# A change to a kernel

A Trainium2 kernel in raw Bass. Each change is traced through the code before it is run; then its result is given, and at the end why.

## The inputs

From the reference program:

~~~python
kernel_name = 'mk_seq_postln_d2_jaxref_r8_6ba805'
~~~

The reference program's inputs, by name, type and shape:

~~~text
L0_attn_inputs: float32 [16, 256, 128]
L0_attn_ln1_g: float32 [128]
L0_attn_ln1_b: float32 [128]
L0_attn_ln2_g: float32 [128]
L0_attn_ln2_b: float32 [128]
L0_attn_tm_mix_k: float32 [128]
L0_attn_tm_mix_v: float32 [128]
L0_attn_tm_mix_r: float32 [128]
L0_attn_tm_Wk: float32 [128, 128]
L0_attn_tm_Wv: float32 [128, 128]
L0_attn_tm_Wr: float32 [128, 128]
L0_attn_time_decay: float32 [128]
L0_attn_time_first: float32 [128]
L0_attn_Wo: float32 [128, 128]
L0_attn_cm_mix_k: float32 [128]
L0_attn_cm_mix_r: float32 [128]
L0_attn_cm_Wk: float32 [128, 512]
L0_attn_cm_Wv: float32 [512, 128]
L0_attn_cm_Wr: float32 [128, 128]
L0_ffn_router_w: float32 [128, 8]
L0_ffn_router_b: float32 [8]
L0_ffn_w1: float32 [8, 128, 1024]
L0_ffn_b1: float32 [8, 1024]
L0_ffn_w2: float32 [8, 512, 128]
L0_ffn_b2: float32 [8, 128]
L1_attn_W_qkv: float32 [128, 384]
L1_attn_qn_w: float32 [128]
L1_attn_kn_w: float32 [128]
L1_attn_W_out: float32 [128, 128]
L1_attn_b_out: float32 [128]
L1_ffn_gamma_x: float32 [128]
L1_ffn_gamma_slot: float32 [128]
L1_ffn_slot_embeds: float32 [8, 64, 128]
L1_ffn_w1: float32 [128, 512]
L1_ffn_w2: float32 [512, 128]
~~~

## The kernel

This version passes the check below. Parts that the changes do not touch are left out, as marked.

~~~python
from contextlib import ExitStack
import concourse.bass as bass
from concourse import mybir
ALU = mybir.AluOpType
ACT = mybir.ActivationFunctionType
F32 = mybir.dt.float32
BF16 = mybir.dt.bfloat16
I32 = mybir.dt.int32
AX = mybir.AxisListType.X
P = 128
U = 2
C_IDENT, C_UPPER, C_BLOCK, C_HEADS = 0, 128, 256, 384
C_FIRST, C_TILE, C_COUNT, C_RESET, C_DIAG, C_END = 400, 408, 448, 480, 736, 752
(V_G1, V_B1, V_G2, V_B2, V_MK, V_MV, V_MR, V_CK, V_CR, V_DECAY, V_FIRST, V_QN, V_N) = range(13)
R_KN, R_BOUT, R_GX, R_GS, R_N = range(5)
class Chain:
    def __init__(self, eng, sem, turn=0, per_turn=0):
        self.eng, self.sem, self.turn, self.per_turn, self.n = eng, sem, turn, per_turn, 0
    def step(self, ins):
        ins.then_inc(self.sem, 1)
        self.n += 1
        return self.n
    def wait(self, n=None):
        n = self.n if n is None else n
        self.eng.wait_ge(self.sem, self.turn * self.per_turn + n if self.per_turn else n)
    def close(self):
        assert self.n == self.per_turn, f"per_turn should be {self.n}"
def settle(eng, sem, value, passed):
    eng.wait_ge(sem, value)
    eng.sem_inc(passed, 1)
def two_layer_kernel(nc, x_in, vecs_in, rows_in, consts_in, w, out):
    SEQ, T, D = x_in.shape
    NT = T // P
    TILES = SEQ * NT
# ... lines 35 to 37 left out
    E, _, GLU = w["w1"].shape
# ... lines 39 to 41 left out
    HEADS = C_FIRST - C_HEADS
    DH = D // HEADS
    SLOTS = w["slots"].shape[0]
    SC = SLOTS // P
    N129 = D + 1
# ... lines 47 to 52 left out
    with ctx:
# ... lines 54 to 57 left out
        def sem(name, scope=ctx):
            made = scope.enter_context(nc.semaphore(name))
            if scope is rwkv_sems:
                used_semaphores.append(made)
            if scope is expert_sems:
                expert_semaphores.append(made)
            return made
        def pair(name, scope=ctx):
            return [sem(f"{name}{u}", scope) for u in range(U)]
        def sb(name, shape, dt=F32, scope=ctx):
            return scope.enter_context(nc.sbuf_tensor(name, shape, dt))
        banks = ctx.enter_context(nc.psum_tensor("banks", [P, 8, 512], F32))
        def bank(u, k, lo=0, hi=512):
            return banks[:, 4 * u + k, lo:hi]
        consts = sb("consts", [P, C_END])
        vecs = sb("vecs", [P, V_N])
        rows = sb("rows", [P, R_N, D])
        router_b = sb("router_b", [P, E])
        ident = consts[:, C_IDENT:C_IDENT + P]
        ones_bf = sb("ones_bf", [P, P], BF16)
        eps = sb("eps", [P, 3, NT])
        EPS_LN, EPS_TM, EPS_RMS = 0, 1, 2
        neg_half = sb("neg_half", [P, 4])
# ... lines 81 to 86 left out
        w_qkv = sb("w_qkv", [P, 3 * D])
        w_out = sb("w_out", [P, D])
# ... lines 89 to 94 stand in the diff
        tile_expert = sb("tile_expert", [P, XTILES], I32)
        consts_in_sem = sem("consts_loaded")
        rows_in_sem = sem("rows_loaded")
# ... lines 98 to 103 stand in the diff
        parts_sem = sem("bias_parts_stored")
        biases_sem = sem("biases_loaded")
# ... lines 106 to 184 left out
        def bufs(name, shape, dt=F32, scope=rw):
            return [sb(f"{name}{u}", shape, dt, scope) for u in range(U)]
# ... lines 187 to 227 left out
            def place(s):
                return s + 2, s + 1, s, s - 1
# ... lines 230 to 237 left out
        with nc.Block() as block:
            @block.sync
            def _(sp):
                def step(parts, n, m, c, r):
# ... lines 242 to 251 left out
                    if parts == "NM":
                        sp.wait_ge(zero_made, 1)
                        sp.dma_start(sorted_x.rearrange("(t p) d -> p t d", p=P),
                                     zeros[:, :].unsqueeze(1).to_broadcast([P, XTILES, D])).then_inc(zeroed_sem, 16)
                    if parts == "NMC":
                        sp.dma_start(w1[:, :, :], w["w1"].rearrange("e p f -> p e f")).then_inc(expert_w_sem, 16)
                        sp.dma_start(w2[:, :, :, :], w["w2"].rearrange("e (c p) d -> p e c d", p=P)
                                     ).then_inc(expert_w_sem, 16)
                        sp.dma_start(w_qkv[:, :], w["W_qkv"]).then_inc(layer1_w_sem, 16)
                        sp.dma_start(w_out[:, :], w["W_out"]).then_inc(layer1_w_sem, 16)
# ... lines 262 to 267 stand in the diff
            @block.tensor
            def _(pe):
                def turn(dst, src, done):
                    for j in range(NT):
                        last = pe.transpose(dst[:, j * P:(j + 1) * P], src[:, j, :], ident)
                    last.then_inc(done, 1)
# ... lines 274 to 405 left out
                def to_rstd(p, k, e, t, u):
                    mean_var, rstd = norms[k]
                    pool.wait_ge(R[f"var{k}"][u], t * NT + NT)
                    p.step(pool.tensor_tensor(rstd[u][:, :], mean_var[u][:, :, 1], eps[:, e, :], ALU.add))
                    p.wait()
                    pool.tensor_tensor(rstd[u][:, :], rstd[u][:, :], neg_half[:, 0:NT], ALU.pow
                                       ).then_inc(R[f"rstd{k}"][u], 1)
# ... lines 413 to 574 left out
        place = sb("place", [P, TILES, E], scope=route)
# ... lines 576 to 646 left out
        def bufs(name, shape, dt=F32, scope=ex):
            return [sb(f"{name}{u}", shape, dt, scope) for u in range(U)]
# ... lines 649 to 682 left out
                def step(parts, s):
                    for u in range(U):
                        if "T" in parts:
                            sp.wait_ge(xg_turned[u], s + 3)
                            sp.dma_start(xg[u][:, :], sorted_x[bass.ds(((s + 2) * U + u) * P, P), :]
                                         ).then_inc(xg_loaded[u], 16)
                    for u in range(U):
                        if "S" in parts:
                            sp.wait_ge(y_rows_ready[u], s + 2)
                            sp.dma_start(sorted_y[bass.ds((s * U + u) * P, P), :], y_rows[u][:, :]
                                         ).then_inc(y_stored[u], 16)
# ... lines 694 to 787 left out
        def bufs(name, shape, dt=F32, scope=l1):
            return [sb(f"{name}{u}", shape, dt, scope) for u in range(U)]
        slot_sq = sb("slot_sq", [P, SC, 2], scope=l1)
        slot_cols = sb("slot_cols", [P, SLOTS], scope=l1)
        square_junk = sb("square_junk", [P, D], scope=l1)
        y_idx = bufs("y_idx", [P, NT], I32)
        y_got = bufs("y_got", [P, NT, D])
# ... lines 795 to 801 stand in the diff
        rstd_e = bufs("rstd_e", [P, NT])
        qk_squares = bufs("qk_squares", [P, NT, 2 * D])
        x_kept = bufs("x_kept", [P, NT, D])
        summed_b = bufs("summed_b", [P, NT, D])
        moments_b = bufs("moments_b", [P, NT, 6])
        mean_var_b = bufs("mean_var_b", [P, NT, 2])
        rstd_b = bufs("rstd_b", [P, NT])
# ... lines 809 to 815 stand in the diff
        q_cols = bufs("q_cols", [P, T])
        k_rows = bufs("k_rows", [P, NT, D])
        v_rows = bufs("v_rows", [P, NT, N129])
        kv_heads = bufs("kv_heads", [P, D + HEADS])
        norm_inv = bufs("norm_inv", [P, NT, HEADS])
# ... lines 821 to 828 stand in the diff
        token_peak = bufs("token_peak", [P, NT], BF16)
        slot_shift = bufs("slot_shift", [SC, SC, P], BF16)
        token_shift = bufs("token_shift", [NT, NT, P], BF16)
        dispatch = bufs("dispatch", [P, NT, SLOTS])
        combine = bufs("combine", [P, SC, T])
        slot_inv = bufs("slot_inv", [P, SC])
        slots_n = bufs("slots_n", [P, SC, D])
        slots_cols = bufs("slots_cols", [P, SLOTS])
        act_cols = bufs("act_cols", [P, HC, SLOTS])
        processed = bufs("processed", [P, SC, N129])
        out_inv = bufs("out_inv", [P, NT])
        final = bufs("final", [P, NT, D])
# ... lines 841 to 848 left out
        wout_read = sem("wout_read", l1)
# ... lines 850 to 852 left out
        pool_a, pool_b, pool_e = pair("pool_a", l1), pair("pool_b", l1), pair("pool_e", l1)
        vec_e = pair("vec_e", l1)
# ... lines 855 to 881 stand in the diff
        def by_slot(s):
            return banks[:, 2 + s // 2, (s % 2) * T:(s % 2 + 1) * T]
        peak_turned = banks[:, 5, 0:P // 2].bitcast(BF16)
        token_turned = banks[:, 4, 0:P // 2].bitcast(BF16)
        with nc.Block() as block:
# ... lines 887 to 894 stand in the diff
                pipeline(sp, step)
                for u in range(U):
                    sp.wait_ge(S["final_stored"][u], 16 + 16 * TURNS)
            @block.tensor
            def _(pe):
                def turn(dst, src, u, done):
                    for j in range(NT):
                        last = pe.transpose(dst[:, j * P:(j + 1) * P], src[u][:, j, 0:D], ident)
                    last.then_inc(S[done][u], 1)
                def step(at, parts):
# ... lines 905 to 908 left out
                    def hidden_chunks(chunks):
                        for c in chunks:
                            if c >= 2:
                                pe.wait_ge(S["gelu_ready"][ub], nb * HC + c - 1)
                            pe.matmul(banks[:, 6 + c % 2, :], ffn_w1[:, c * P:(c + 1) * P], slots_cols[ub][:, :],
                                      start=True, stop=True).then_inc(S["hid_ready"][ub], 1)
                    def process(slots):
                        for s in slots:
                            for c in range(HC):
# ... lines 918 to 923 stand in the diff
                        for j in range(NT):
# ... lines 925 to 949 stand in the diff
                        pe.wait_ge(S["v_rows_ready"][ua], na + 1)
                        turn(banks[:, 0, :], q_rows, ua, "q_turned")
                        for j in range(NT):
# ... lines 953 to 967 stand in the diff
                            last = pe.matmul(banks[:, 4 + j, :], ones_bf[0:SC, :],
# ... lines 969 to 998 stand in the diff
                            for s in range(SC):
                                last = pe.matmul(banks[:, 7, j * N129:(j + 1) * N129],
# ... lines 1001 to 1030 stand in the diff
                last.then_inc(slot_turned, 1)
                pe.wait_ge(slot_cols_ready, 1)
# ... lines 1033 to 1035 left out
            def _(act):
# ... lines 1037 to 1043 left out
                def step(at, parts):
                    a, f, b = "A" in parts, "F" in parts, "B" in parts
                    ua, na = at(1)
                    uf, nf = at(0)
                    ub, nb = at(-1)
                    def gelus(chunks):
                        for c in chunks:
# ... lines 1051 to 1099 stand in the diff
                for u in range(U):
                    pool.memset(v_rows[u][:, :, D:D + 1], 1.0).then_inc(ones_set, 1)
                    pool.memset(xn[u][:, :, D:D + 1], 1.0).then_inc(ones_set, 1)
                    pool.memset(processed[u][:, :, D:D + 1], 1.0).then_inc(ones_set, 1)
# ... lines 1104 to 1110 left out
                def gather(u, n):
                    settle(pool, S["idx_ready"][u], n + 1, pool_passed)
                    for j in range(NT):
                        pool.indirect_dma_start(y_got[u][:, j, :], None, sorted_y,
# ... lines 1115 to 1127 stand in the diff
                        c.step(pool.tensor_scalar(qk_rms[ua][:, :], qk_sq[ua][:, :], 1.0 / D, 1e-6,
                                                  ALU.mult, ALU.add))
                        c.wait()
# ... lines 1131 to 1136 left out
                    if "F" in parts:
                        u, n = at(0)
                        pool.wait_ge(S["xc_ready"][u], n * NT + NT)
# ... lines 1140 to 1167 stand in the diff
            @block.vector
            def _(dve):
# ... lines 1170 to 1172 left out
                p.wait()
                dve.sem_inc(mix_read, 1)
                dve.sem_inc(wout_read, 1)
                for u in range(U):
                    dve.sem_inc(S["final_stored"][u], 16)
                    dve.sem_inc(S["mix_added"][u], 1)
                def stats_of(c, src, moments, mean_var, done):
                    for j in range(NT):
                        c.step(dve.bn_stats(moments[:, j, :], src[:, j, :]))
# ... lines 1182 to 1191 stand in the diff
                    a, f, b = "A" in parts, "F" in parts, "B" in parts
                    ua, na = at(1)
                    uf, nf = at(0)
                    ub, nb = at(-1)
# ... lines 1196 to 1209 left out
                    if a:
                        dve.wait_ge(S["qk_squared"][ua], na + 1)
# ... lines 1212 to 1217 stand in the diff
                            dve.tensor_scalar(q_rows[ua][:, j, :], banks[:, j, 0:D], qk_rms[ua][:, j:j + 1],
                                              None, ALU.mult).then_inc(S["q_rows_ready"][ua], 1)
                        for j in range(NT):
                            ca.step(dve.scalar_tensor_tensor(k_rows[ua][:, j, :], banks[:, j, D:2 * D],
                                                             qk_rms[ua][:, NT + j:NT + j + 1], rows[:, R_KN, :],
                                                             ALU.mult, ALU.mult))
                        ca.wait()
# ... lines 1225 to 1255 stand in the diff
                        ca.wait()
                        ca.step(dve.reciprocal(norm_inv[ua][:, :, :], norm_inv[ua][:, :, :]))
                        ca.wait()
                        dve.tensor_tensor(att[ua][:, :, :].rearrange("p j (h d) -> p j h d", d=DH),
# ... lines 1260 to 1278 stand in the diff
                        ca.step(dve.tensor_tensor(summed[ua][:, :, :], xb_bias[ua][:, :, :],
                                                  banks[:, 1, 0:T].rearrange("p (j d) -> p j d", d=D), ALU.add))
# ... lines 1281 to 1286 stand in the diff
                        dve.wait_ge(S["kept"][ub], nb + 1)
                        cb.step(dve.reciprocal(out_inv[ub][:, :], o[:, :, D]))
                        cb.wait()
# ... lines 1290 to 1292 left out
                            cb.step(last)
# ... lines 1294 to 1326 stand in the diff
            "L0_attn_tm_mix_v", "L0_attn_tm_mix_r", "L0_attn_cm_mix_k", "L0_attn_cm_mix_r",
            "L0_attn_time_decay", "L0_attn_time_first", "L1_attn_qn_w"]
_ROWS = ["L1_attn_kn_w", "L1_attn_b_out", "L1_ffn_gamma_x", "L1_ffn_gamma_slot"]
# ... lines 1330 to 1360 left out
    rows = give("rows_dram", _np.stack([_np.asarray(inputs[n]) for n in _ROWS], axis=0))
    consts = give("consts_dram", _constants(_np))
# ... lines 1363 to 1370 left out
~~~

## The check

Each version is built for the chip and then run in the instruction-level simulator with its race detector on. The run must end, and the outputs must be finite and agree with the reference within bounds. A version can fail by a data race, a semaphore race, a deadlock, NaN or inf, wrong values, a read of memory that it has not written, or a refusal by the build. The simulator fills memory that was never written with NaN and refuses most reads of bytes that still belong to an earlier tile.

## Change 1, to the kernel above

~~~diff
--- before.py
+++ after.py
@@ -89,6 +89,7 @@
         ffn_w1 = sb("ffn_w1", [P, HID])
         ffn_w2 = sb("ffn_w2", [P, HC, D])
         slot_rows = sb("slot_rows", [P, SC, D])
+        gx_col = sb("gx_col", [P, 1])
         xa = sb("xa", [P, TILES, D])
         logits = sb("logits", [P, TILES, E])
         slot_of = sb("slot_of", [P, TILES], I32)
@@ -98,6 +99,7 @@
         rwkv_w_sem = sem("rwkv_weights_loaded")
         expert_w_sem = sem("expert_weights_loaded")
         layer1_w_sem = sem("layer1_weights_loaded")
+        gx_sem = sem("gamma_x_loaded")
         zeroed_sem = sem("sorted_x_zeroed")
         vec_passed = sem("vec_passed")
         pool_passed = sem("pool_passed")
@@ -262,6 +264,7 @@
                         sp.dma_start(ffn_w1[:, :], w["ffn_w1"]).then_inc(layer1_w_sem, 16)
                         sp.dma_start(ffn_w2[:, :, :], w["ffn_w2"].rearrange("(c p) d -> p c d", p=P)).then_inc(layer1_w_sem, 16)
                         sp.dma_start(slot_rows[:, :, :], w["slots"].rearrange("(c p) d -> p c d", p=P)).then_inc(layer1_w_sem, 16)
+                        sp.dma_start(gx_col[:, :], rows_in[R_GX:R_GX + 1, :].rearrange("o d -> d o")).then_inc(gx_sem, 16)
                 pipeline(sp, step)
                 sp.wait_ge(parts_sem, 16)
                 sp.dma_start(biases[:, :], bias_parts).then_inc(biases_sem, 16)
@@ -795,7 +798,8 @@
         summed = bufs("summed", [P, NT, D])
         moments = bufs("moments_a", [P, NT, 6])
         mean_var = bufs("mean_var_a", [P, NT, 2])
-        rstd = bufs("rstd_a", [P, NT])
+        rstd = bufs("rstd_a", [P, 2 * NT])
+        var_eps = bufs("var_eps", [P, 2 * NT])
         summed_e = bufs("summed_e", [P, NT, D])
         moments_e = bufs("moments_e", [P, NT, 6])
         mean_var_e = bufs("mean_var_e", [P, NT, 2])
@@ -809,7 +813,6 @@
         xb = bufs("xb", [P, NT, D])
         xb_bias = bufs("xb_bias", [P, NT, D])
         cols = bufs("cols", [P, T])
-        junk = bufs("junk", [P, D])
         qk_sq = bufs("qk_sq", [P, 2 * NT])
         qk_rms = bufs("qk_rms", [P, 2 * NT])
         q_rows = bufs("q_rows", [P, NT, D])
@@ -821,8 +824,6 @@
         att = bufs("att", [P, NT, D])
         att_cols = bufs("att_cols", [P, T])
         xc = bufs("xc", [P, NT, D])
-        xc_sq = bufs("xc_sq", [P, NT])
-        xc_rms = bufs("xc_rms", [P, NT])
         xn = bufs("xn", [P, NT, N129])
         xn_cols = bufs("xn_cols", [P, T])
         slot_peak = bufs("slot_peak", [P, SC], BF16)
@@ -855,27 +856,28 @@
         names = """idx_ready y_gathered var_a rstd_a var_b rstd_b var_e rstd_e qk_squared kept mix_added xb_ready xb_bias_ready xb_turned xb_cols_ready
             qk_ready qk_sq_ready qk_rms_ready q_rows_ready k_rows_ready v_rows_ready
             q_turned q_cols_ready kv_sum_ready kv_heads_ready att_ready att_rows_ready att_turned
-            att_cols_ready wout_ready xc_ready xc_sq_ready xc_rms_ready xn_ready xn_turned
+            att_cols_ready wout_ready xc_ready xn_ready xn_turned
             xn_cols_ready by_slot_ready slot_peak_ready slot_peak_turned slot_shift_ready
             by_token_ready token_peak_ready by_token_shifted dispatch_ready token_peak_turned
             token_shift_ready by_slot_shifted combine_ready slots_ready slots_n_ready slots_turned
             slots_cols_ready hid_ready gelu_ready proc_ready processed_ready mix_ready
             final_ready final_stored""".split()
         S = {n: pair(n, l1) for n in names}
-        STEPS_LOOPED = 2 * ((SEQ - 4) // 2)
-        last_looped = STEPS_LOOPED
+        STEPS_LOOPED = 2 * ((SEQ - 5) // 2)
+        last_looped = STEPS_LOOPED + 1
+        STAGES = (("G", 3), ("E", 2), ("A", 1), ("F", 0), ("B", -1), ("C", -2))
         def pipeline(eng, step):
             def place(turn, k):
                 return k % 2, turn + k // 2
-            for s in range(-3, 1):
+            for s in range(-3, 2):
                 step(lambda k, s=s: place(0, s + k), live(s))
             with eng.Fori(0, STEPS_LOOPED // 2) as i:
-                for s in (1, 2):
-                    step(lambda k, s=s: place(i, s + k), "GEAFB")
-            for s in range(last_looped + 1, SEQ + 1):
+                for s in (2, 3):
+                    step(lambda k, s=s: place(i, s + k), "GEAFBC")
+            for s in range(last_looped + 1, SEQ + 2):
                 step(lambda k, s=s: place(0, s + k), live(s))
         def live(s):
-            return "".join(part for part, k in (("G", 3), ("E", 2), ("A", 1), ("F", 0), ("B", -1)) if 0 <= s + k < SEQ)
+            return "".join(part for part, k in STAGES if 0 <= s + k < SEQ)
         def tile_of(u, n):
             return bass.ds((n * 2 + u) * NT, NT)
         LT, L = banks[:, 2:4, :], banks[:, 4:6, :]
@@ -887,8 +889,8 @@
             @block.sync
             def _(sp):
                 def step(at, parts):
-                    if "B" in parts:
-                        u, n = at(-1)
+                    if "C" in parts:
+                        u, n = at(-2)
                         sp.wait_ge(S["final_ready"][u], n * NT + NT)
                         sp.dma_start(out_rows[bass.ds(n * 2 + u, 1)].squeeze(0), final[u][:, :, :]
                                      ).then_inc(S["final_stored"][u], 16)
@@ -918,6 +920,11 @@
                                 last = pe.matmul(banks[:, 6, s * D:(s + 1) * D], act_cols[ub][:, c, s * P:(s + 1) * P],
                                                  ffn_w2[:, c, :], start=(c == 0), stop=(c == HC - 1))
                         return last
+                    if f:
+                        pe.wait_ge(S["xn_ready"][uf], nf * NT + NT)
+                        if b:
+                            pe.wait_ge(S["slots_n_ready"][ub], nb + 1)
+                        turn(banks[:, 4, :], xn, uf, "xn_turned")
                     if a:
                         pe.wait_ge(S["xb_cols_ready"][ua], na + 1)
                         pe.wait_ge(wout_read, na * 2 + ua + 1)
@@ -925,25 +932,29 @@
                             last = pe.matmul(banks[:, j, 0:3 * D], cols[ua][:, j * P:(j + 1) * P], w_qkv[:, :],
                                              start=True, stop=True)
                         last.then_inc(S["qk_ready"][ua], 1)
+                    if b:
+                        pe.wait_ge(S["slots_n_ready"][ub], nb + 1)
+                        for s in range(SC):
+                            last = pe.transpose(banks[:, 6, s * P:(s + 1) * P], slots_n[ub][:, s, :], ident)
+                        last.then_inc(S["slots_turned"][ub], 1)
                     if f:
-                        pe.wait_ge(S["xn_ready"][uf], nf * NT + NT)
-                        turn(banks[:, 4, :], xn, uf, "xn_turned")
+                        pe.wait_ge(S["xn_cols_ready"][uf], nf + 1)
+                        if b:
+                            pe.wait_ge(S["combine_ready"][ub], nb + 1)
+                        for s in range(SC):
+                            last = pe.matmul(by_slot(s), slot_cols[:, s * P:(s + 1) * P], xn_cols[uf][:, :],
+                                             start=(s % 2 == 0), stop=False, skip_group_check=True)
+                        last.then_inc(S["by_slot_ready"][uf], 1)
                     if b:
                         pe.wait_ge(S["slots_cols_ready"][ub], nb + 1)
                         pe.wait_ge(mix_read, nb * 2 + ub + 1)
                         hidden_chunks((0, 1))
                     if f:
-                        pe.wait_ge(S["xn_cols_ready"][uf], nf + 1)
-                        for s in range(SC):
-                            last = pe.matmul(by_slot(s), slot_cols[:, s * P:(s + 1) * P], xn_cols[uf][:, :],
-                                             start=(s % 2 == 0), stop=False, skip_group_check=True)
-                        last.then_inc(S["by_slot_ready"][uf], 1)
-                    if b:
-                        hidden_chunks((2, 3))
-                    if f:
                         pe.wait_ge(S["slot_peak_ready"][uf], nf + 1)
                         pe.transpose(peak_turned[0:SC, :], slot_peak[uf][:, :], ident_bf[:, :]
                                      ).then_inc(S["slot_peak_turned"][uf], 1)
+                    if b:
+                        hidden_chunks((2,))
                     if a:
                         pe.wait_ge(S["q_rows_ready"][ua], na * NT + NT)
                         pe.wait_ge(S["k_rows_ready"][ua], na + 1)
@@ -953,15 +964,37 @@
                             last = pe.matmul(banks[:, 1, 0:N129], k_rows[ua][:, j, :], v_rows[ua][:, j, :],
                                              start=(j == 0), stop=(j == NT - 1))
                         last.then_inc(S["kv_sum_ready"][ua], 1)
+                    if b:
+                        hidden_chunks((3,))
+                    if a:
+                        pe.wait_ge(S["q_cols_ready"][ua], na + 1)
+                        pe.wait_ge(S["kv_heads_ready"][ua], na * 2 + 2)
+                        for j in range(NT):
+                            last = pe.matmul(banks[:, 1, j * (D + HEADS):(j + 1) * (D + HEADS)],
+                                             q_cols[ua][:, j * P:(j + 1) * P], kv_heads[ua][:, :],
+                                             start=True, stop=True)
+                        last.then_inc(S["att_ready"][ua], 1)
                     if f:
                         pe.wait_ge(S["slot_shift_ready"][uf], nf + 1)
                         for j in range(NT):
                             last = pe.matmul(banks[:, 4 + j, :], xn_cols[uf][:, j * P:(j + 1) * P], slot_cols[:, :],
                                              start=True, stop=False, skip_group_check=True)
                         last.then_inc(S["by_token_ready"][uf], 1)
+                    if a:
+                        pe.wait_ge(S["att_rows_ready"][ua], na + 1)
+                        turn(banks[:, 0, :], att, ua, "att_turned")
                     if b:
                         pe.wait_ge(S["gelu_ready"][ub], nb * HC + HC)
-                        process((0, 1))
+                        process((0,))
+                    if a:
+                        pe.wait_ge(S["att_cols_ready"][ua], na + 1)
+                        for j in range(NT):
+                            last = pe.matmul(banks[:, 1, j * D:(j + 1) * D],
+                                             att_cols[ua][:, j * P:(j + 1) * P], w_out[:, :],
+                                             start=True, stop=True)
+                        last.then_inc(S["wout_ready"][ua], 1)
+                    if b:
+                        process((1,))
                     if f:
                         pe.wait_ge(S["token_peak_ready"][uf], nf + 1)
                         for j in range(NT):
@@ -969,30 +1002,28 @@
                                              slot_shift[uf][:, :, :].rearrange("c s p -> c (s p)"),
                                              start=False, stop=True, skip_group_check=True)
                         last.then_inc(S["by_token_shifted"][uf], 1)
-                    if a:
-                        pe.wait_ge(S["q_cols_ready"][ua], na + 1)
-                        pe.wait_ge(S["kv_heads_ready"][ua], na * 2 + 2)
-                        for j in range(NT):
-                            last = pe.matmul(banks[:, 1, j * (D + HEADS):(j + 1) * (D + HEADS)],
-                                             q_cols[ua][:, j * P:(j + 1) * P], kv_heads[ua][:, :],
-                                             start=True, stop=True)
-                        last.then_inc(S["att_ready"][ua], 1)
                     if b:
                         process((2, 3)).then_inc(S["proc_ready"][ub], 1)
+                    ue, ne = at(2)
+                    if "E" in parts:
+                        pe.wait_ge(S["xb_ready"][ue], ne * NT + NT)
+                        turn(banks[:, 0, :], xb, ue, "xb_turned")
                     if f:
                         pe.wait_ge(S["dispatch_ready"][uf], nf * NT + NT)
                         pe.transpose(token_turned[0:NT, :], token_peak[uf][:, :], ident_bf[:, :]
                                      ).then_inc(S["token_peak_turned"][uf], 1)
-                    if a:
-                        pe.wait_ge(S["att_rows_ready"][ua], na + 1)
-                        turn(banks[:, 0, :], att, ua, "att_turned")
-                    if a:
-                        pe.wait_ge(S["att_cols_ready"][ua], na + 1)
-                        for j in range(NT):
-                            last = pe.matmul(banks[:, 1, j * D:(j + 1) * D],
-                                             att_cols[ua][:, j * P:(j + 1) * P], w_out[:, :],
-                                             start=True, stop=True)
-                        last.then_inc(S["wout_ready"][ua], 1)
+                        for s in range(SC):
+                            dst = banks[:, 4 + s // 2, P + (s % 2) * N129:P + (s % 2 + 1) * N129]
+                            for j in range(NT):
+                                last = pe.matmul(dst, dispatch[uf][:, j, s * P:(s + 1) * P], xn[uf][:, j, :],
+                                                 start=(j == 0), stop=(j == NT - 1))
+                        last.then_inc(S["slots_ready"][uf], 1)
+                        pe.wait_ge(S["token_shift_ready"][uf], nf + 1)
+                        shift = token_shift[uf][:, :, :].rearrange("c j p -> c (j p)")
+                        for s in range(SC):
+                            last = pe.matmul(by_slot(s), ones_bf[0:NT, :], shift,
+                                             start=False, stop=True, skip_group_check=True)
+                        last.then_inc(S["by_slot_shifted"][uf], 1)
                     if b:
                         pe.wait_ge(S["processed_ready"][ub], nb + 1)
                         for j in range(NT):
@@ -1001,30 +1032,6 @@
                                                  combine[ub][:, s, j * P:(j + 1) * P], processed[ub][:, s, :],
                                                  start=(s == 0), stop=(s == SC - 1))
                         last.then_inc(S["mix_ready"][ub], 1)
-                    if f:
-                        pe.wait_ge(S["token_shift_ready"][uf], nf + 1)
-                        shift = token_shift[uf][:, :, :].rearrange("c j p -> c (j p)")
-                        for s in range(SC):
-                            last = pe.matmul(by_slot(s), ones_bf[0:NT, :], shift,
-                                             start=False, stop=True, skip_group_check=True)
-                        last.then_inc(S["by_slot_shifted"][uf], 1)
-                    if f:
-                        for s in range(SC):
-                            dst = banks[:, 4 + s // 2, P + (s % 2) * N129:P + (s % 2 + 1) * N129]
-                            for j in range(NT):
-                                last = pe.matmul(dst, dispatch[uf][:, j, s * P:(s + 1) * P], xn[uf][:, j, :],
-                                                 start=(j == 0), stop=(j == NT - 1))
-                        last.then_inc(S["slots_ready"][uf], 1)
-                    ue, ne = at(2)
-                    if "E" in parts:
-                        pe.wait_ge(S["xb_ready"][ue], ne * NT + NT)
-                        turn(banks[:, 0, :], xb, ue, "xb_turned")
-                    if f:
-                        pe.wait_ge(S["slots_n_ready"][uf], nf + 1)
-                        pe.wait_ge(S["combine_ready"][uf], nf + 1)
-                        for s in range(SC):
-                            last = pe.transpose(banks[:, 2, s * P:(s + 1) * P], slots_n[uf][:, s, :], ident)
-                        last.then_inc(S["slots_turned"][uf], 1)
                 pe.wait_ge(slot_rows_ready, SC)
                 for s in range(SC):
                     last = pe.transpose(banks[:, 0, s * P:(s + 1) * P], slot_rows[:, s, :], ident)
@@ -1051,49 +1058,44 @@
                             act.wait_ge(S["hid_ready"][ub], nb * HC + c + 1)
                             act.activation(act_cols[ub][:, c, :], banks[:, 6 + c % 2, :], ACT.Gelu
                                            ).then_inc(S["gelu_ready"][ub], 1)
+                    if f:
+                        act.wait_ge(S["xn_turned"][uf], nf + 1)
+                        act.activation(xn_cols[uf][:, :], banks[:, 4, 0:T], ACT.Identity, scale=gx_col[:, 0:1]
+                                       ).then_inc(S["xn_cols_ready"][uf], 1)
                     if a:
                         act.wait_ge(S["qk_ready"][ua], na + 1)
+                        act.activation(qk_squares[ua][:, :, :], banks[:, 0:2, 0:2 * D], ACT.Square
+                                       ).then_inc(S["qk_squared"][ua], 1)
                         act.activation(v_rows[ua][:, :, 0:D], banks[:, 0:2, 2 * D:3 * D], ACT.Copy
                                        ).then_inc(S["v_rows_ready"][ua], 1)
-                        act.activation(qk_squares[ua][:, :, :], banks[:, 0:2, 0:2 * D], ACT.Square
-                                       ).then_inc(S["qk_squared"][ua], 1)
-                    if f:
-                        act.wait_ge(S["xn_turned"][uf], nf + 1)
-                        act.activation(xn_cols[uf][:, :], banks[:, 4, 0:T], ACT.Copy).then_inc(S["xn_cols_ready"][uf], 1)
                     if b:
-                        gelus((0, 1))
-                    if b:
-                        gelus((2, 3))
+                        act.wait_ge(S["slots_turned"][ub], nb + 1)
+                        act.activation(slots_cols[ub][:, :], banks[:, 6, :], ACT.Identity, scale=gx_col[:, 0:1]
+                                       ).then_inc(S["slots_cols_ready"][ub], 1)
+                        gelus((0, 1, 2))
                     if a:
                         act.wait_ge(S["q_turned"][ua], na + 1)
                         act.activation(q_cols[ua][:, :], banks[:, 0, 0:T], ACT.Relu, scale=vec(V_QN)
                                        ).then_inc(S["q_cols_ready"][ua], 1)
+                    if b:
+                        gelus((3,))
+                    if a:
+                        act.wait_ge(S["att_turned"][ua], na + 1)
+                        act.activation(att_cols[ua][:, :], banks[:, 0, 0:T], ACT.Copy).then_inc(S["att_cols_ready"][ua], 1)
                     if f:
                         act.wait_ge(S["by_token_shifted"][uf], nf + 1)
                         for j in range(NT):
                             act.activation(dispatch[uf][:, j, :], banks[:, 4 + j, :], ACT.Exp
                                            ).then_inc(S["dispatch_ready"][uf], 1)
-                    if a:
-                        act.wait_ge(S["att_turned"][ua], na + 1)
-                        act.activation(att_cols[ua][:, :], banks[:, 0, 0:T], ACT.Copy).then_inc(S["att_cols_ready"][ua], 1)
+                    if "E" in parts:
+                        ue, ne = at(2)
+                        act.wait_ge(S["xb_turned"][ue], ne + 1)
+                        act.activation(cols[ue][:, :], banks[:, 0, 0:T], ACT.Copy).then_inc(S["xb_cols_ready"][ue], 1)
                     if f:
                         act.wait_ge(S["by_slot_shifted"][uf], nf + 1)
                         act.activation(combine[uf][:, :, :].rearrange("p (b c) t -> p b (c t)", b=2), LT, ACT.Exp
                                        ).then_inc(S["combine_ready"][uf], 1)
-                    if "E" in parts:
-                        ue, ne = at(2)
-                        act.wait_ge(S["xb_turned"][ue], ne + 1)
-                        act.activation(cols[ue][:, :], banks[:, 0, 0:T], ACT.Copy).then_inc(S["xb_cols_ready"][ue], 1)
-                    if a:
-                        act.wait_ge(S["xc_ready"][ua], na * NT + NT)
-                        for j in range(NT):
-                            act.activation(junk[ua][:, :], xc[ua][:, j, :], ACT.Square,
-                                           accum_out=xc_sq[ua][:, j:j + 1]).then_inc(S["xc_sq_ready"][ua], 1)
-                            act.wait_ge(S["xc_sq_ready"][ua], na * NT + j + 1)
-                    if f:
-                        act.wait_ge(S["slots_turned"][uf], nf + 1)
-                        act.activation(slots_cols[uf][:, :], banks[:, 2, :], ACT.Copy
-                                       ).then_inc(S["slots_cols_ready"][uf], 1)
+                act.wait_ge(gx_sem, 16)
                 pipeline(act, step)
             @block.gpsimd
             def _(pool):
@@ -1115,13 +1117,17 @@
                                                 bass.IndirectOffsetOnAxis(ap=y_idx[u][:, j:j + 1], axis=0)
                                                 ).then_inc(S["y_gathered"][u], 16)
                 def step(at, parts):
-                    a, b = "A" in parts, "B" in parts
+                    a = "A" in parts
                     ua, na = at(1)
                     def to_rstd(u, var_sem, value, mv, dst, done, c):
                         pool.wait_ge(var_sem, value)
                         c.step(pool.tensor_tensor(dst[u][:, :], mv[u][:, :, 1], eps[:, EPS_LN, :], ALU.add))
                         c.wait()
                         pool.tensor_tensor(dst[u][:, :], dst[u][:, :], neg_half[:, 0:NT], ALU.pow).then_inc(done, 1)
+                    if "C" in parts:
+                        u, n = at(-2)
+                        to_rstd(u, S["var_b"][u], n * NT + NT, mean_var_b, rstd_b, S["rstd_b"][u],
+                                Chain(pool, pool_b[u], n, 1))
                     if a:
                         c = Chain(pool, pool_a[ua], na, 3)
                         settle(pool, S["qk_sq_ready"][ua], na + 1, pool_passed)
@@ -1140,28 +1146,23 @@
                         pool.wait_ge(S["mix_added"][u], n + 1)
                         pool.tensor_tensor(x_kept[u][:, :, :], xc[u][:, :, :], zeros[:, :].unsqueeze(1).to_broadcast([P, NT, D]),
                                            ALU.add).then_inc(S["kept"][u], 1)
+                    if "E" in parts:
+                        u, n = at(2)
+                        to_rstd(u, S["var_e"][u], n * NT + NT, mean_var_e, rstd_e, S["rstd_e"][u],
+                                Chain(pool, pool_e[u], n, 1))
                     if a:
                         pool.wait_ge(S["xb_ready"][ua], na * NT + NT)
                         pool.tensor_tensor(xb_bias[ua][:, :, :], xb[ua][:, :, :],
                                            rows[:, R_BOUT, :].unsqueeze(1).to_broadcast([P, NT, D]), ALU.add
                                            ).then_inc(S["xb_bias_ready"][ua], 1)
-                    if "E" in parts:
-                        u, n = at(2)
-                        to_rstd(u, S["var_e"][u], n * NT + NT, mean_var_e, rstd_e, S["rstd_e"][u],
-                                Chain(pool, pool_e[u], n, 1))
-                    if a:
-                        to_rstd(ua, S["var_a"][ua], na * NT + NT, mean_var, rstd, S["rstd_a"][ua], c)
-                        settle(pool, S["xc_sq_ready"][ua], na * NT + NT, pool_passed)
-                        c.step(pool.tensor_scalar(xc_rms[ua][:, :], xc_sq[ua][:, :], 1e-24, 1.0 / D,
-                                                  ALU.max, ALU.mult))
+                        pool.wait_ge(S["var_a"][ua], na * NT + NT)
+                        c.step(pool.tensor_tensor(var_eps[ua][:, 0:NT], mean_var[ua][:, :, 1], eps[:, EPS_LN, :], ALU.add))
+                        c.step(pool.tensor_scalar(var_eps[ua][:, NT:2 * NT], mean_var[ua][:, :, 1], 1e-24 / D * 1e-5,
+                                                  None, ALU.max))
                         c.wait()
-                        pool.tensor_tensor(xc_rms[ua][:, :], xc_rms[ua][:, :], neg_half[:, 0:NT], ALU.pow
-                                           ).then_inc(S["xc_rms_ready"][ua], 1)
+                        pool.tensor_tensor(rstd[ua][:, :], var_eps[ua][:, :], neg_half[:, 0:2 * NT], ALU.pow
+                                           ).then_inc(S["rstd_a"][ua], 1)
                         c.close()
-                    if b:
-                        u, n = at(-1)
-                        to_rstd(u, S["var_b"][u], n * NT + NT, mean_var_b, rstd_b, S["rstd_b"][u],
-                                Chain(pool, pool_b[u], n, 1))
                 for u in range(U):
                     pool.wait_ge(y_stored[u], 16 + 16 * (XTILES // U))
                 pipeline(pool, step)
@@ -1182,10 +1183,10 @@
                     settle(dve, c.sem, c.turn * c.per_turn + c.n, vec_passed)
                     for j in range(NT):
                         dve.bn_aggr(mean_var[:, j, :], moments[:, j, :]).then_inc(done, 1)
-                def normalised(dst, src, mean_var, rstd, done):
+                def normalised(dst, src, mean_var, rstd, done, at=0):
                     for j in range(NT):
-                        dve.tensor_scalar(dst[:, j, :], src[:, j, :], mean_var[:, j, 0:1],
-                                          rstd[:, j:j + 1], ALU.subtract, ALU.mult).then_inc(done, 1)
+                        dve.tensor_scalar(dst[:, j, 0:D], src[:, j, :], mean_var[:, j, 0:1],
+                                          rstd[:, at + j:at + j + 1], ALU.subtract, ALU.mult).then_inc(done, 1)
                 def indices(u, n):
                     dve.tensor_copy(y_idx[u][:, :], slot_of[:, tile_of(u, n)]).then_inc(S["idx_ready"][u], 1)
                 def step(at, parts):
@@ -1212,6 +1213,10 @@
                         dve.tensor_reduce(qk_sq[ua][:, :].rearrange("p (m j) -> p j m", j=NT),
                                           qk_squares[ua][:, :, :].rearrange("p j (m d) -> p j m d", d=D),
                                           AX, ALU.add).then_inc(S["qk_sq_ready"][ua], 1)
+                    if f:
+                        dve.wait_ge(S["by_slot_ready"][uf], nf + 1)
+                        dve.tensor_reduce(slot_peak[uf][:, :], LT.rearrange("p b (c t) -> p (b c) t", t=T),
+                                          AX, ALU.max, negate=True).then_inc(S["slot_peak_ready"][uf], 1)
                     if a:
                         dve.wait_ge(S["qk_rms_ready"][ua], na + 1)
                         for j in range(NT):
@@ -1225,31 +1230,23 @@
                         dve.tensor_scalar(k_rows[ua][:, :, :], k_rows[ua][:, :, :], 0.0, None, ALU.max
                                           ).then_inc(S["k_rows_ready"][ua], 1)
                     if f:
-                        dve.wait_ge(S["by_slot_ready"][uf], nf + 1)
-                        dve.tensor_reduce(slot_peak[uf][:, :], LT.rearrange("p b (c t) -> p (b c) t", t=T),
-                                          AX, ALU.max, negate=True).then_inc(S["slot_peak_ready"][uf], 1)
                         dve.wait_ge(S["slot_peak_turned"][uf], nf + 1)
                         dve.tensor_tensor(slot_shift[uf][:, :, :],
                                           consts[0:SC, C_DIAG:C_DIAG + SC].unsqueeze(2).to_broadcast([SC, SC, P]),
                                           peak_turned[0:SC, :].unsqueeze(1).to_broadcast([SC, SC, P]),
                                           ALU.mult).then_inc(S["slot_shift_ready"][uf], 1)
-                    if e:
-                        dve.wait_ge(S["y_gathered"][ue], ne * 16 * NT + 16 * NT)
-                        ce.step(dve.tensor_tensor(summed_e[ue][:, :, :], xa[:, tile_of(ue, ne), :],
-                                                  y_got[ue][:, :, :], ALU.add))
-                        ce.wait()
-                        stats_of(ce, summed_e[ue], moments_e[ue], mean_var_e[ue], S["var_e"][ue])
-                        ce.close()
-                    if f:
-                        dve.wait_ge(S["by_token_ready"][uf], nf + 1)
-                        dve.tensor_reduce(token_peak[uf][:, :], L, AX, ALU.max, negate=True
-                                          ).then_inc(S["token_peak_ready"][uf], 1)
                     if a:
                         dve.wait_ge(S["kv_sum_ready"][ua], na + 1)
                         dve.tensor_tensor(kv_heads[ua][:, 0:D], consts[:, C_BLOCK:C_BLOCK + D], banks[:, 1, 0:D],
                                           ALU.mult).then_inc(S["kv_heads_ready"][ua], 1)
                         dve.tensor_scalar(kv_heads[ua][:, D:D + HEADS], consts[:, C_HEADS:C_HEADS + HEADS],
                                           banks[:, 1, D:D + 1], None, ALU.mult).then_inc(S["kv_heads_ready"][ua], 1)
+                    if "C" in parts:
+                        uc, nc_ = at(-2)
+                        dve.wait_ge(S["final_stored"][uc], nc_ * 16 + 16)
+                        dve.wait_ge(S["rstd_b"][uc], nc_ + 1)
+                        normalised(final[uc], summed_b[uc], mean_var_b[uc], rstd_b[uc], S["final_ready"][uc])
+                    if a:
                         o = banks[:, 1, 0:NT * (D + HEADS)].rearrange("p (j n) -> p j n", j=NT)
                         dve.wait_ge(S["att_ready"][ua], na + 1)
                         ca.step(dve.tensor_scalar(norm_inv[ua][:, :, :], o[:, :, D:D + HEADS], 1e-6, None, ALU.add))
@@ -1260,19 +1257,17 @@
                                           o[:, :, 0:D].rearrange("p j (h d) -> p j h d", d=DH),
                                           norm_inv[ua][:, :, :].unsqueeze(3).to_broadcast([P, NT, HEADS, DH]),
                                           ALU.mult).then_inc(S["att_rows_ready"][ua], 1)
-                    if b:
-                        dve.wait_ge(S["proc_ready"][ub], nb + 1)
-                        dve.tensor_copy(processed[ub][:, :, 0:D], banks[:, 6, :].rearrange("p (s d) -> p s d", d=D)
-                                        ).then_inc(S["processed_ready"][ub], 1)
+                    if f:
+                        dve.wait_ge(S["by_token_ready"][uf], nf + 1)
+                        dve.tensor_reduce(token_peak[uf][:, :], L, AX, ALU.max, negate=True
+                                          ).then_inc(S["token_peak_ready"][uf], 1)
                     if e:
-                        dve.wait_ge(S["rstd_e"][ue], ne + 1)
-                        normalised(xb[ue], summed_e[ue], mean_var_e[ue], rstd_e[ue], S["xb_ready"][ue])
-                    if f:
-                        dve.wait_ge(S["token_peak_turned"][uf], nf + 1)
-                        dve.tensor_tensor(token_shift[uf][:, :, :],
-                                          consts[0:NT, C_DIAG:C_DIAG + NT].unsqueeze(2).to_broadcast([NT, NT, P]),
-                                          token_turned[0:NT, :].unsqueeze(1).to_broadcast([NT, NT, P]),
-                                          ALU.mult).then_inc(S["token_shift_ready"][uf], 1)
+                        dve.wait_ge(S["y_gathered"][ue], ne * 16 * NT + 16 * NT)
+                        ce.step(dve.tensor_tensor(summed_e[ue][:, :, :], xa[:, tile_of(ue, ne), :],
+                                                  y_got[ue][:, :, :], ALU.add))
+                        ce.wait()
+                        stats_of(ce, summed_e[ue], moments_e[ue], mean_var_e[ue], S["var_e"][ue])
+                        ce.close()
                     if a:
                         dve.wait_ge(S["wout_ready"][ua], na + 1)
                         dve.wait_ge(S["xb_bias_ready"][ua], na + 1)
@@ -1281,6 +1276,34 @@
                         ca.wait()
                         dve.sem_inc(wout_read, 1)
                         stats_of(ca, summed[ua], moments[ua], mean_var[ua], S["var_a"][ua])
+                        ca.close()
+                    if e:
+                        dve.wait_ge(S["rstd_e"][ue], ne + 1)
+                        normalised(xb[ue], summed_e[ue], mean_var_e[ue], rstd_e[ue], S["xb_ready"][ue])
+                    if b:
+                        dve.wait_ge(S["proc_ready"][ub], nb + 1)
+                        dve.tensor_copy(processed[ub][:, :, 0:D], banks[:, 6, :].rearrange("p (s d) -> p s d", d=D)
+                                        ).then_inc(S["processed_ready"][ub], 1)
+                    if f:
+                        dve.wait_ge(S["token_peak_turned"][uf], nf + 1)
+                        dve.tensor_tensor(token_shift[uf][:, :, :],
+                                          consts[0:NT, C_DIAG:C_DIAG + NT].unsqueeze(2).to_broadcast([NT, NT, P]),
+                                          token_turned[0:NT, :].unsqueeze(1).to_broadcast([NT, NT, P]),
+                                          ALU.mult).then_inc(S["token_shift_ready"][uf], 1)
+                    if a:
+                        dve.wait_ge(S["rstd_a"][ua], na + 1)
+                        normalised(xn[ua], summed[ua], mean_var[ua], rstd[ua], S["xn_ready"][ua], NT)
+                        normalised(xc[ua], summed[ua], mean_var[ua], rstd[ua], S["xc_ready"][ua])
+                    if f:
+                        s = banks[:, 4:6, P:P + 2 * N129].rearrange("p b (c n) -> p b c n", n=N129)
+                        inv = slot_inv[uf][:, :].rearrange("p (b c) -> p b c", b=2)
+                        dve.wait_ge(S["slots_ready"][uf], nf + 1)
+                        cf.step(dve.reciprocal(inv, s[:, :, :, D]))
+                        cf.wait()
+                        dve.tensor_tensor(slots_n[uf][:, :, :].rearrange("p (b c) d -> p b c d", b=2),
+                                          s[:, :, :, 0:D], inv.unsqueeze(3).to_broadcast([P, 2, 2, D]), ALU.mult
+                                          ).then_inc(S["slots_n_ready"][uf], 1)
+                        cf.close()
                     if b:
                         o = banks[:, 7, 0:NT * N129].rearrange("p (j n) -> p j n", n=N129)
                         dve.wait_ge(S["mix_ready"][ub], nb + 1)
@@ -1294,33 +1317,8 @@
                         cb.wait()
                         dve.sem_inc(mix_read, 1)
                         dve.sem_inc(S["mix_added"][ub], 1)
-                    if a:
-                        dve.wait_ge(S["rstd_a"][ua], na + 1)
-                        normalised(xc[ua], summed[ua], mean_var[ua], rstd[ua], S["xc_ready"][ua])
-                    if f:
-                        s = banks[:, 4:6, P:P + 2 * N129].rearrange("p b (c n) -> p b c n", n=N129)
-                        inv = slot_inv[uf][:, :].rearrange("p (b c) -> p b c", b=2)
-                        dve.wait_ge(S["slots_ready"][uf], nf + 1)
-                        cf.step(dve.reciprocal(inv, s[:, :, :, D]))
-                        cf.wait()
-                        dve.tensor_tensor(slots_n[uf][:, :, :].rearrange("p (b c) d -> p b c d", b=2),
-                                          s[:, :, :, 0:D], inv.unsqueeze(3).to_broadcast([P, 2, 2, D]), ALU.mult
-                                          ).then_inc(S["slots_n_ready"][uf], 1)
-                        cf.close()
-                    if b:
                         stats_of(cb, summed_b[ub], moments_b[ub], mean_var_b[ub], S["var_b"][ub])
                         cb.close()
-                    if a:
-                        dve.wait_ge(S["xc_rms_ready"][ua], na + 1)
-                        for j in range(NT):
-                            dve.scalar_tensor_tensor(xn[ua][:, j, 0:D], xc[ua][:, j, :], xc_rms[ua][:, j:j + 1],
-                                                     rows[:, R_GX, :], ALU.mult, ALU.mult
-                                                     ).then_inc(S["xn_ready"][ua], 1)
-                        ca.close()
-                    if b:
-                        dve.wait_ge(S["final_stored"][ub], nb * 16 + 16)
-                        dve.wait_ge(S["rstd_b"][ub], nb + 1)
-                        normalised(final[ub], summed_b[ub], mean_var_b[ub], rstd_b[ub], S["final_ready"][ub])
                 pipeline(dve, step)
         l1.close()
 _COLUMNS = ["L0_attn_ln1_g", "L0_attn_ln1_b", "L0_attn_ln2_g", "L0_attn_ln2_b", "L0_attn_tm_mix_k",
~~~

### Trace

1. Diff in order.
- `gx_col` [P,1], `gx_sem`, and one more DMA in the "NMC" step.
- `rstd` widened to 2*NT, `var_eps` new; `junk`, `xc_sq`, `xc_rms` and their semaphores gone.
- A stage C at offset -2; loop bounds changed.
- SP stores `final` in C.
- PE: xn transposes (bank 4) moved first; slots_n transposes moved to B in bank 6; by_slot (banks 2, 3), hidden chunks (6, 7), attention (0, 1), process (6) interleaved anew; slots matmuls (4, 5) placed right after the token_peak transpose (4), before the `token_shift_ready` wait.
- ACT: same reordering, gx scale on `xn_cols` and `slots_cols`, Square before v_rows.
- Pool: rstd_b in C, joint rstd for xc and xn.
- DVE: xn taken from `summed`, B's mix after A's normalise, final in C.

2. Loop indices. Take SEQ = 8 as an example: `STEPS_LOOPED` = 2, `last_looped` = 3. The prologue is s = -3..1, the loop s = 2, 3 with i = 0, the tail s = 4..9. At s = 2, C is tile 0 and G tile 5; at s = 3, G is tile 6. Both steps are full. `place(i, s+k)` gives parity k%2 and turn i + k//2: s = 3, C gives (1, 0), tile 1. At s = 9 only C is live, tile 7. Each tile meets each stage once.

3. gx algebra. Before, xn carried `rows[:, R_GX, :]`. Now xn is unscaled; `xn_cols` and `slots_cols` have d on partitions and are multiplied by `gx_col[:, 0:1]`. slots_n is linear in xn, so the factor commutes, and the two logit matmuls both use `xn_cols`. The DMA turns a [1, 128] row into [128, 1]; only ACT reads it, after `act.wait_ge(gx_sem, 16)`. The writer is ordered before the first read.

4. Joint rstd. Old: xc = (summed-mean)(var+eps)^-0.5, then mean xc^2 = var/(var+eps). The product is (summed-mean)*var^-0.5, clamped at var >= 1e-24/D*1e-5 = 7.8e-32, which matches columns NT..2NT for an eps of 1e-5, and that number is normal in fp32. The pow uses `neg_half[:, 0:4]` of a [P,4] tile. Chain c takes one step for qk and two here, total 3, as `Chain(pool, pool_a[ua], na, 3)` asks.

5. xc overwrite. Does DVE overwrite xc[ua] (tile s+1) before Pool has copied tile s-1 of the same parity? The kept wait in B now comes after `normalised(xc[ua], ...)`. DVE first waits `rstd_a[ua]`, whose pow Pool issues in step s, after the kept copy of step s-1. The Trainium skill states that GpSimd's queue is FIFO, that each Q7 core moves to an instruction only after its share of the previous one, and that completion needs all eight. The pow's completion therefore implies the copy's.

6. Stage C. Pool waits `var_b[u]` n*NT+NT, set at the end of DVE's step s-1; DVE waits `rstd_b` nc_+1 and `final_stored` nc_*16+16 (seeded 16). summed_b[uc] and B's summed_b[ub] have opposite parity, so nothing is overwritten early.

7. Cycle hunt in a full step. PE: xn turn, qkv, slots turn, by_slot, hidden 0-1, peak, hidden 2, q turn and kv, hidden 3, att, by_token, att turn, process 0, wout, process 1, shift, process 2-3, xb turn, token turn and slots, by_slot shift, mix. ACT: xn_cols, squares, v_rows, slots_cols, gelu 0-2, q_cols, gelu 3, att_cols, dispatch, cols, combine. DVE: qk reduce, slot_peak, q/k rows, slot_shift, kv_heads, final, att, token_peak, var_e, summed, xb, processed, token_shift, xn/xc, slots_n, mix. Each wait names something placed earlier on its producer, for example gelu 2 after hidden 2, and xb_ready after wout_ready. Pool's rstd_e comes before xb_bias, and var_e precedes summed on DVE. No cycle appears.

8. Banks 6, 7, 2, 3. The slots_n transposes write bank 6 after the previous turn's `processed_ready` was waited on in mix. Hidden chunk 0 overwrites bank 6 only after `slots_cols_ready`. Chunk 1 in bank 7 has `mix_read` nb*2+ub+1. by_slot waits `combine_ready[ub]`. These close.

9. Banks 4 and 5, early part. The xn turn to bank 4 waits `slots_n_ready[ub]`, so the previous slots are read. The peak goes to bank 5; by_token overwrites both after `slot_shift_ready` and after `xn_cols_ready`. Dispatch is read before the token transpose, by `dispatch_ready` nf*NT+NT.

10. Banks 4 and 5, late part. `token_turned = banks[:, 4, 0:P // 2]`. PE writes it and increments `token_peak_turned`. DVE then waits `token_peak_turned` and reads `token_turned[0:NT, :]` in bank 4, partitions 0-1, to make token_shift. What keeps PE out of bank 4 meanwhile? The next PE instructions are the slots matmuls: for s = 0, 1, `dst = banks[:, 4 + s // 2, P + ...]`, bank 4, columns 128..385, all 128 partitions. `pe.wait_ge(S["token_shift_ready"][uf], nf + 1)` stands after that loop. In the removed code this wait and the by_slot shift preceded the slots matmuls.

11. Does another wait close it? Between the transpose and the s = 0 matmul there is none; the last wait is `dispatch_ready`, which precedes the transpose. DVE's read cannot begin before the transpose finishes, so it falls beside or after the four bank-4 matmuls with no order. The byte ranges are disjoint (columns 0..63 against 128..385), but bank and quadrant 0 are the same. The Trainium skill states that a TensorE write and a VectorE read in one bank and quadrant collide even at disjoint columns. The situation recurs for every tile.

12. A second, milder pair: ACT now posts `qk_squared` before reading v_rows from banks 0 and 1, and DVE's q_rows read of those banks waits only on `qk_rms_ready`. Those are two unordered reads of one bank; reads against reads also collide on the chip, though in time they are likely apart.

13. Weighing. Values, indices, counts and the wait graph hold. The unordered bank 4 pair is there for every tile, so a detector working by order should report it; if the check goes only by bytes or by actual overlap, it may slip through. The forecast is a data race by a PSUM bank conflict, between PE's slots matmuls and DVE's read of `token_turned`.

Verdict before the run: it fails with a data race (chance of passing: 24 in 100).

### Result

The version failed with a data race.

~~~text
PsumBankConflict: PSUM bank conflict (core 0): DVE READ(banks) and the earlier Activation READ(banks) both use PSUM bank 0, partitions 0-31, and nothing orders them: the earlier instruction is Activation instruction #326 and engine DVE is only synchronized with Activation instructions through #325.
Prior Instruction I-3610 : ACT Activation out=[dt.float32@v_rows0_set:[[258, 128], [129, 2], [1, 128]]] in=[dt.float32@banks_set+256:[[4096, 128], [512, 2], [1, 128]], 0, 1, 0] func=ActivationFunctionType.Copy  update:S[v_rows_ready0]++1
Current Instruction I-4182 : DVE TensorScalarPtr wait:S[qk_rms_ready0]>=1 out=[dt.float32@q_rows0_set:[[256, 128], [1, 128]]] in=[dt.float32@banks_set:[[4096, 128], [1, 128]], dt.float32@qk_rms0_set:[[4, 128], [1, 1]]] op0=AluOpType.mult reverse0=False op1=AluOpType.bypass reverse1=False apply_transpose=False is_tensor_scalar_addr=False is_scalar_tensor_tensor=False is_tensor_tensor_scan=False negate_second_output=False  update:S[q_rows_ready0]++1
~~~

## Trying a fix

Step 12 found this: Activation #326 is the `v_rows` copy (I-3610), posted after `qk_squared`; the DVE `q_rows` read (I-4182) waits on `qk_rms_ready0`, covering ACT through #325. Bank 0 needs a `v_rows_ready` wait. Steps 10 and 11 name another pair, in bank 4, mended too.

~~~diff
--- before.py
+++ after.py
@@ -1013,4 +1013,5 @@
                         pe.transpose(token_turned[0:NT, :], token_peak[uf][:, :], ident_bf[:, :]
                                      ).then_inc(S["token_peak_turned"][uf], 1)
+                        pe.wait_ge(S["token_shift_ready"][uf], nf + 1)
                         for s in range(SC):
                             dst = banks[:, 4 + s // 2, P + (s % 2) * N129:P + (s % 2 + 1) * N129]
@@ -1019,5 +1020,4 @@
                                                  start=(j == 0), stop=(j == NT - 1))
                         last.then_inc(S["slots_ready"][uf], 1)
-                        pe.wait_ge(S["token_shift_ready"][uf], nf + 1)
                         shift = token_shift[uf][:, :, :].rearrange("c j p -> c (j p)")
                         for s in range(SC):
@@ -1221,4 +1221,6 @@
                         dve.wait_ge(S["qk_rms_ready"][ua], na + 1)
                         for j in range(NT):
+                            if j == 0:
+                                dve.wait_ge(S["v_rows_ready"][ua], na + 1)
                             dve.tensor_scalar(q_rows[ua][:, j, :], banks[:, j, 0:D], qk_rms[ua][:, j:j + 1],
                                               None, ALU.mult).then_inc(S["q_rows_ready"][ua], 1)
~~~

The `v_rows_ready` wait puts both ACT reads before DVE's reads of banks 0 and 1, and Square stays first. The moved `token_shift_ready` wait keeps PE out of bank 4 until `token_turned` is read. Neither closes a cycle: ACT's copy needs only `qk_ready`, and `token_shift` needs only earlier PE work. The counts stay one per tile. The risk is a further fault hidden in the reordered stages or in left-out lines. Chance of passing: 84 in 100.

The patched version passed the check.

The run confirms that the two mends, printed as three hunks, pass together; neither was tested alone, and the patched version was not run on a chip. The `v_rows_ready` wait cures the reported pair. The moved wait gives up overlap of all the slots matmuls, bank 5's included, with the making of `token_shift`. The forecast's "`token_shift` needs only earlier PE work" is false: on DVE it also stands behind `dve.wait_ge(S["rstd_e"][ue], ne + 1)`, which Pool answers.

## Why change 1 failed

Before the change the `v_rows` Copy came first, and the Square's `qk_squared` after it covered both reads on ScalarE's strict FIFO queue. The Trainium skill's PSUM page decides the case: two engines' accesses to one bank and quadrant need an order, reads included.

That page says that overlapping reads raise `PSUM_COLLISION` and mostly return wrong data. Whether the two reads overlap on a chip was not tried: VectorE first needs a reduce and Pool operations.

The trace in hindsight. The forecast got the kind of failure right, but steps 10, 11 and 13 put the conflict at "PE's slots matmuls and DVE's read of `token_turned`" in bank 4, and the run reported another pair. Step 12 had that pair and its missing wait, but ranked it "milder"; it should have decided.

The bank 4 pair does look unordered in the failing code, likely a second fault, though no run reported it. The patched version orders it by the moved `token_shift_ready` wait. The failing run settles that a read against a read by two engines in one PSUM bank and quadrant, with no order, is reported. Step 4's eps of 1e-5 rests on left-out lines.

To carry over. When two reads of one PSUM bank on one engine are swapped, check which of them posts the semaphore that another engine's access to the same bank and quadrant depends on. A read that now stands after the one that posts is no longer covered by that semaphore and needs some other order; read against read counts too.
